# A change to a kernel

A Trainium2 kernel in Tile for eight cores. Each change is traced through the code before it is run; then its result is given, and at the end why.

## The inputs

From the reference program:

~~~python
kernel_name = 'mk_adaln_d1_jaxref_r4_0a29e5'
_drawn_inputs = setup_float32
def setup_float32(seed: int=0):
    np.random.seed(seed)
    _w = jnp.asarray
    def _L0_attn_setup():
        import jax, jax.numpy as jnp
        import numpy as np
        B, C, L = (64, 128, 1024)
        key = jax.random.key(0)
        x = jax.random.normal(key, (B, C, L), dtype=jnp.float32)
        return {'x': x}
    _L0_attn_in = _L0_attn_setup()
    def _L0_ffn_setup():
        import jax, jax.numpy as jnp
        import numpy as np
        D_MODEL = 1024
        D_FF = 2752
        key = jax.random.key(0)
        k1, k2, k3, k4 = jax.random.split(key, 4)
        x = jax.random.normal(k1, (2, 512, D_MODEL), dtype=jnp.float32)
        W_gate = jax.random.normal(k2, (D_FF, D_MODEL), dtype=jnp.float32) * D_MODEL ** (-0.5)
        W_up = jax.random.normal(k3, (D_FF, D_MODEL), dtype=jnp.float32) * D_MODEL ** (-0.5)
        W_down = jax.random.normal(k4, (D_MODEL, D_FF), dtype=jnp.float32) * D_FF ** (-0.5)
        return {'x': x, 'W_gate': W_gate, 'W_up': W_up, 'W_down': W_down}
    _L0_ffn_in = _L0_ffn_setup()
    _L0_c = _w((lambda *s: np.random.randn(*s).astype(np.float32) * 0.05)(2, 1024))
    _L0_wmod = _w((lambda *s: np.random.randn(*s).astype(np.float32) * 0.05)(1024, 6 * 1024) * 1024 ** (-0.5))
    _d = {'L0_attn_x': _L0_attn_in['x'], 'L0_ffn_W_gate': _L0_ffn_in['W_gate'], 'L0_ffn_W_up': _L0_ffn_in['W_up'], 'L0_ffn_W_down': _L0_ffn_in['W_down'], 'L0_c': _L0_c, 'L0_wmod': _L0_wmod}
    _x0 = _d['L0_attn_x']
    _d['L0_attn_x'] = jax.random.normal(jax.random.fold_in(jax.random.key(0), 1), (2, 2048, 1024), dtype=_x0.dtype)
    del _x0
    return _d
def setup_float32(seed=0):
    import zlib
    import numpy as np
    out = dict(_drawn_inputs(seed))
    spreads = {}
    factors = {}
    for name, (base, spread) in spreads.items():
        noise = np.random.default_rng([zlib.crc32(name.encode()), seed]).standard_normal(out[name].shape)
        drawn = base * np.exp(spread * noise) if base else spread * noise
        out[name] = jnp.asarray(drawn.astype(out[name].dtype))
    for name, factor in factors.items():
        out[name] = (out[name] * factor).astype(out[name].dtype)
    return out
def setup_inputs():
    return {k: jnp.asarray(v).astype(jnp.bfloat16) for k, v in setup_float32(0).items()}
~~~

## The kernel

This version passes the check below.

~~~python
import numpy as np
import concourse.bass as bass
import concourse.tile as tile
from concourse import mybir
from concourse.masks import make_identity
from concourse.replica_groups import get_cc_xor_peer_info
ALL = ("core_a", "core_b", "hbm")
BF = mybir.dt.bfloat16
F32 = mybir.dt.float32
ACTF = mybir.ActivationFunctionType
ALU = mybir.AluOpType
GROUPS = [list(range(8))]
NB = 8
NJ = 21
LEFT = 64
CHUNKS = [[0, 1], [2, 3, 4], [5, 6, 7, 8, 9], [10, 11, 12, 13, 14], [15, 16, 17, 18, 19, 20, 21]]
WDCH = [list(range(0, 11)), list(range(11, 22))]
def input_shard_spec():
    return {
        "L0_attn_x": (None, ALL, None),
        "L0_ffn_W_gate": (None, ALL),
        "L0_ffn_W_up": (None, ALL),
        "L0_ffn_W_down": (ALL, None),
    }
def kernel(tc, ins, outs):
    nc = tc.nc
    x_d = ins["L0_attn_x"]
    wg_d = ins["L0_ffn_W_gate"]
    wu_d = ins["L0_ffn_W_up"]
    wd_d = ins["L0_ffn_W_down"]
    c_d = ins["L0_c"]
    wm_d = ins["L0_wmod"]
    out = outs[0]
    sel_d = nc.inline_tensor(np.kron(np.eye(2), np.tile(np.eye(5), (8, 1))).astype(np.float32), name="sel_tab")
    hl_d = nc.inline_tensor(np.kron(np.eye(8), np.tile(np.eye(2), (2, 1))).astype(np.float32), name="hl_tab")
    big = tc.tile_pool(name="big", bufs=1)
    per = tc.tile_pool(name="per", bufs=1)
    wrk = tc.tile_pool(name="wrk", bufs=3)
    with big as big, per as per, wrk as wrk, tc.tile_pool(name="drp", bufs=1, space=bass.MemoryType.DRAM) as drp:
        A0 = 0
        B0 = 45056
        C0 = B0 + 47104
        D0 = C0 + 22528
        E0 = D0 + 5120
        F0 = E0 + 8192
        H20 = F0 + 11008
        X10 = H20 + 8192
        XK0 = X10 + 8192
        def tl(pool, shape, dt, name, **k):
            return pool.tile(shape, dt, name=name, **k)
        ch_cols = [sum(256 if j < NJ else 128 for j in ch) for ch in CHUNKS]
        ch_off = [A0, A0 + 8192, A0 + 20480, B0, B0 + 20480]
        st_off = [0, 1024, 2560, 5120, 7680]
        V, SC, GP, PE = nc.vector, nc.scalar, nc.gpsimd, nc.tensor
        SC.preload_act_table_set("natural_log_exp_and_others")
        c_sb = tl(per, [16, 128], BF, "c_sb")
        SC.dma_start(c_sb[:], c_d[:, :].rearrange("b (k p) -> (b k) p", p=128))
        sel = tl(per, [80, 10], F32, "sel")
        hl = tl(per, [32, 16], F32, "hl")
        selb = tl(per, [80, 10], BF, "selb")
        SC.dma_start(sel[:], sel_d[:, :])
        SC.dma_start(hl[:], hl_d[:, :])
        pid = nc.sync.partition_id()
        xs = tl(big, [128, 4, 1024], BF, "xs", offset=B0)
        for i in (0, 2, 1, 3):
            nc.sync.dma_start(xs[:, i, :], x_d[i // 2, (i % 2) * 128:(i % 2 + 1) * 128, :])
        wm = [tl(big, [128, 8, 384], BF, f"wm{h}", offset=B0 + 8192 + 6144 * h) for h in range(2)]
        def load_wm(h):
            for u in range(2):
                nc.sync.dma_start(
                    wm[h][:, 4 * u:4 * u + 4, :],
                    wm_d[512 * u:512 * (u + 1), bass.ds(pid * 384 + 3072 * h, 384)].rearrange("(k p) c -> p k c", p=128))
        NE = 5
        wgu_e = [tl(big, [128, NE * 128], BF, f"w_e{u}", offset=D0 + 2560 * u) for u in range(2)]
        LN = NJ - 2 * NE
        LR = NJ - NE
        w_c1 = [tl(big, [128, NE * 4, 32], BF, f"w_c1{u}", offset=B0 + 20480 + 1280 * u) for u in range(2)]
        w_lt = [tl(big, [128, LN * 4, 32], BF, f"w_lt{u}", offset=B0 + 23040 + 2816 * u) for u in range(2)]
        w_lf = [tl(big, [128, 2, 32], BF, f"w_lf{u}", offset=B0 + 28672 + 128 * u) for u in range(2)]
        wd_e = tl(big, [128, 4, NE * 32], BF, "wd_e", offset=C0 + 12288)
        wd_r = tl(big, [128, 4, LR * 32], BF, "wd_r", offset=C0 + 12288 + 1280)
        wd_lf = tl(big, [128, 4, 32], BF, "wd_lf", offset=C0 + 12288 + 5376)
        def load_early(j0, j1):
            for w_sb, w_d in zip(wgu_e, (wg_d, wu_d)):
                v = w_d[0:NE * 128, :].rearrange("(p j) d -> p j d", j=NE)
                nc.sync.dma_start(w_sb[:, j0 * 128:j1 * 128].rearrange("p (j d) -> p j d", d=128), v[:, j0:j1, :])
        def load_squares(w_sb, w_d, j0, j1):
            v = w_d[NE * 128:NJ * 128, :].rearrange("(h r) d -> h r d", h=32)
            for i in range(4):
                nc.sync.dma_start(w_sb[32 * i:32 * i + 32], v[:, 4 * (j0 - NE):4 * (j1 - NE), 32 * i:32 * i + 32])
        def load_late():
            for w_sb, w_d in zip(w_c1, (wg_d, wu_d)):
                load_squares(w_sb, w_d, NE, 2 * NE)
            for w_sb, w_f, w_d in zip(w_lt, w_lf, (wg_d, wu_d)):
                load_squares(w_sb, w_d, 2 * NE, NJ)
                v = w_d[NJ * 128:2752, :].rearrange("(n h) d -> h n d", h=32)
                for i in range(4):
                    nc.sync.dma_start(w_f[32 * i:32 * i + 32], v[:, :, 32 * i:32 * i + 32])
            for i in range(4):
                for w_sb, o, n in ((wd_e, 0, NE * 32), (wd_r, NE * 128, LR * 32)):
                    nc.sync.dma_start(w_sb[32 * i:32 * i + 32], wd_d[:, o + n * i:o + n * (i + 1)].rearrange("(q a) f -> a q f", a=32))
            for i in range(4):
                nc.sync.dma_start(wd_lf[32 * i:32 * i + 32],
                                  wd_d[:, 2688 + 32 * (i % 2):2720 + 32 * (i % 2)].rearrange("(q a) f -> a q f", a=32))
        load_wm(0)
        load_early(0, NE)
        load_wm(1)
        ident = tl(per, [128, 128], BF, "ident")
        make_identity(nc, ident[:])
        oh = tl(per, [128, 64], BF, "oh")
        V.memset(oh[:], 0.0)
        V.memset(oh[:, 31:32], 1.0)
        ones = tl(per, [128, 128], BF, "ones")
        V.memset(ones[:], 1.0 / 1024.0)
        cst = tl(per, [128, 4, 128], BF, "cst")
        V.memset(cst[:], 0.0)
        for g in range(4):
            V.memset(cst[32 * g:32 * g + 32, g, :], 1.0 / 32.0)
        idf = tl(per, [128, 128], F32, "idf")
        make_identity(nc, idf[:])
        cse = tl(per, [128, 4, 128], BF, "cse")
        GP.memset(cse[:], 0.0)
        msk = tl(per, [128, 2], F32, "msk")
        for g in range(4):
            q = slice(32 * g, 32 * g + 32)
            GP.tensor_copy(cse[q, g, :].rearrange("p (r c) -> p r c", c=32),
                           ident[q, 32 * g:32 * g + 32].rearrange("p (r c) -> p r c", r=1).to_broadcast([32, 4, 32]))
            GP.tensor_scalar(msk[q, 0:1], ident[q, 32 * g + g // 2:32 * g + g // 2 + 1], -1.0, None, op0=ALU.mult)
            GP.tensor_copy(msk[q, 1:2], ident[q, 32 * g + 2 + g // 2:32 * g + 3 + g // 2])
        epst = tl(per, [128, 1], F32, "epst")
        V.memset(epst[:], 1e-5)
        stage = [tl(big, [128, ch_cols[i]], BF, f"stage{i}", offset=F0 + st_off[i]) for i in range(5)]
        stage_d = [tl(per, [128, 11, 128], BF, f"stage_d{i}") for i in range(2)]
        x1T = tl(big, [128, NB, 512], BF, "x1T", offset=X10)
        h2 = tl(big, [128, NB, 512], BF, "h2", offset=H20)
        strow = tl(big, [128, 2, 256], BF, "strow", offset=B0 + 36864)
        K1 = tl(per, [128, 3, 8], F32, "K1")
        K2 = tl(per, [128, 3, 8], F32, "K2")
        K3 = tl(per, [128, 3, 8], F32, "K3")
        K4 = tl(per, [128, 3, 8], F32, "K4")
        AS = tl(per, [128, 8, 32], BF, "AS")
        GP.memset(AS[:], 0.0)
        GP.memset(K2[:, 2, :], 0.0)
        GP.memset(K3[:, 0, :], 0.0)
        def first_chunk(i, alloc):
            pt = alloc([128, 1024], BF, "ptw")
            for n, (j, u) in enumerate((j, u) for j in CHUNKS[i] for u in range(2)):
                PE.transpose(pt[:, 128 * n:128 * n + 128], wgu_e[u][:, j * 128:(j + 1) * 128], ident[:])
            return lambda ev, a, b: ev(stage[i][:, a:b], pt[:, a:b])
        def turn_w(i, part=None):
            js = [j for j in CHUNKS[i] if j < NJ]
            src = w_c1 if i == 2 else w_lt
            o = js[0] - (NE if i == 2 else 2 * NE)
            dst = stage[i][:, 0:len(js) * 256].rearrange("p (j u h n) -> p j u n h", u=2, n=4, h=32)
            for n in range(*(part or (0, 2 * len(js)))):
                u, q = n // len(js), n % len(js)
                V.transpose(dst[:, q, u], src[u][:, 4 * (o + q):4 * (o + q) + 4, :])
            if len(js) < len(CHUNKS[i]):
                for u in range(2):
                    V.transpose(stage[i][:, len(js) * 256 + 64 * u:len(js) * 256 + 64 * u + 64],
                                w_lf[u][:].rearrange("p n d -> p (n d)"))
        def turn_wd(js):
            for j in js:
                if j < NE:
                    V.transpose(stage_d[j // 11][:, j % 11, :], wd_e[:].rearrange("p q (h j) -> p j q h", j=NE)[:, j])
                elif j < NJ:
                    V.transpose(stage_d[j // 11][:, j % 11, :],
                                wd_r[:].rearrange("p q (h j n) -> p j q h n", h=8, n=4)[:, j - NE])
                else:
                    V.transpose(stage_d[j // 11][:, j % 11, :], wd_lf[:].rearrange("p q h -> p (q h)"))
        wgu = [None] * 5
        def send_chunk(i):
            wgu[i] = tl(big, [128, 8, ch_cols[i]], BF, f"wgu{i}", offset=ch_off[i])
            with tc.collective(replica_groups=GROUPS, shared_outs=[wgu[i][:]], sems=1, stream=f"w{i % 2}") as cc:
                inc = cc.remote_dma_broadcast_einops(wgu[i][:], stage[i][:], remote_sem=cc.sems[0], repeat="R p f -> S p R f")
                cc.wait_inc(cc.sems[0], inc, acquire=[wgu[i][:]])
        psA = tc.tile_pool(name="psA", bufs=1, space=bass.MemoryType.PSUM)
        ET = mybir.EngineType
        sched = tc.manual_schedule(engines={ET.PE, ET.DVE, ET.Activation, ET.Pool})
        sched.__enter__()
        with psA as ps:
            def trt(shape, dt, name):
                return tl(ps, shape, dt, name, tag="tr", bufs=2)
            def rowt(name):
                return tl(ps, [128, 512], F32, name, tag="row", bufs=2)
            def xbt(name, shape=(128, 512), dt=F32):
                return tl(ps, list(shape), dt, name, tag="xb", bufs=4)
            G0 = tl(per, [32, 384], F32, "modG0")
            open0 = tc.collective(replica_groups=GROUPS, shared_outs=[G0[:]], sems=1, stream="mod0")
            cc0 = open0.__enter__()
            z = tl(big, [128, 4, 1024], BF, "z", offset=B0 + 20480)
            mv = tl(per, [128, 4, 2], F32, "mv")
            rs = tl(per, [128, 4], F32, "rs")
            junk = tl(big, [128, 1024], BF, "junk", offset=C0 + 20480)
            nm = tl(per, [128, 2], F32, "nm")
            qaa = tl(big, [128, 2, 1024], BF, "qaa", offset=C0)
            qab = tl(big, [128, 2, 1024], BF, "qab", offset=C0 + 4096)
            qbb = tl(big, [128, 2, 1024], BF, "qbb", offset=C0 + 8192)
            st = [tl(per, [128, 2, 6], F32, f"st{i}") for i in range(4)]
            def bn(i, h):
                V.bn_stats(st[i][:, h, :], xs[:, i, 512 * h:512 * (h + 1)])
            def aggr(i):
                V.bn_aggr(mv[:, i, :], st[i][:].rearrange("p a b -> p (a b)"))
            def rstd(i, sc=1.0):
                SC.activation(rs[:, i:i + 1], mv[:, i, 1:2], ACTF.Ln, bias=epst[:], scale=sc)
                SC.activation(rs[:, i:i + 1], rs[:, i:i + 1], ACTF.Exp, scale=-0.5)
            def zap(i):
                V.tensor_scalar(z[:, i, :], xs[:, i, :], mv[:, i, 0:1], rs[:, i:i + 1], op0=ALU.subtract, op1=ALU.mult)
            sp = xbt("sp")
            seen = [0]
            def tsum(q, t, src):
                for g in range(4):
                    PE.matmul(sp[32 * g:32 * g + 32, 0:256], oh[:, 31 - q:63 - q], src[:, t, 256 * g:256 * (g + 1)],
                              start=(seen[0] == 0), stop=(seen[0] == 9), tile_position=(0, 32 * g), skip_group_check=True)
                seen[0] += 1
            cT = tl(per, [128, 16], F32, "cT")
            th = tl(per, [128, 16], F32, "th")
            scT = tl(per, [128, 2, 16], BF, "scT")
            ps_c = trt([128, 16], BF, "ps_c")
            PE.transpose(ps_c[:], c_sb[:], ident[0:16, 0:16])
            bn(0, 0)
            bn(0, 1)
            aggr(0)
            SC.activation(junk[:], xs[:, 2, :], ACTF.Copy, accum_out=nm[:, 0:1])
            rstd(0)
            SC.activation(th[:], ps_c[:], ACTF.Exp, scale=-1.0)
            bn(1, 0)
            V.tensor_scalar(nm[:, 1:2], nm[:, 0:1], -1.0 / 1024.0, None, op0=ALU.mult)
            V.tensor_scalar(mv[:, 2, 0:1], nm[:, 0:1], 1.0 / 1024.0, None, op0=ALU.mult)
            SC.activation(junk[:], xs[:, 2, :], ACTF.Square, bias=nm[:, 1:2], accum_out=mv[:, 2, 1:2])
            bn(1, 1)
            aggr(1)
            V.tensor_copy(cT[:], ps_c[:])
            GP.tensor_scalar(th[:], th[:], 1.0, None, op0=ALU.add)
            zap(0)
            V.reciprocal(th[:], th[:])
            GP.tensor_tensor(th[:], th[:], cT[:], op=ALU.mult)
            GP.tensor_copy(scT[:, 0, :], th[:])
            GP.tensor_tensor(scT[:, 1, :], th[:], scT[:, 0, :], op=ALU.subtract)
            rstd(2, 1.0 / 1024.0)
            rstd(1)
            bn(3, 0)
            zap(2)
            GP.tensor_tensor(qbb[:, 0, :], z[:, 2, :], z[:, 2, :], op=ALU.mult)
            bn(3, 1)
            aggr(3)
            zap(1)
            SC.activation(qaa[:, 0, :], z[:, 0, :], ACTF.Square)
            rstd(3)
            V.tensor_tensor(qab[:, 0, :], z[:, 0, :], z[:, 2, :], op=ALU.mult)
            zap(3)
            V.tensor_tensor(qab[:, 1, :], z[:, 1, :], z[:, 3, :], op=ALU.mult)
            SA, CA, GA = range(3)
            scv = scT[:].rearrange("p u (b k) -> p (u b) k", k=8)
            def mod_rows(h, copy):
                pm = rowt(f"pm{h}")
                for k in range(8):
                    for g in range(4):
                        PE.matmul(pm[32 * g:32 * g + 4, 0:96], scv[:, :, k], wm[h][:, k, 96 * g:96 * (g + 1)], start=(k == 0), stop=(k == 7),
                                  tile_position=(0, 32 * g), skip_group_check=True)
                row = tl(per, [4, 384], (F32, BF)[h], f"modrow{h}")
                parts = [lambda g=g, copy=copy: (copy or V.tensor_copy)(row[:, 96 * g:96 * g + 96], pm[32 * g:32 * g + 4, 0:96]) for g in range(4)]
                if copy is None:
                    return row, parts
                for f in parts:
                    f()
                return row
            def mod_send(h, row):
                if h == 0:
                    inc = cc0.remote_dma_broadcast_einops(G0[:], row[:], remote_sem=cc0.sems[0], repeat="R b f -> S (R b) f")
                    cc0.wait_inc(cc0.sems[0], inc, acquire=[G0[:]])
                    open0.__exit__(None, None, None)
                    return G0
                G = tl(per, [32, 384], BF, f"modG{h}")
                with tc.collective(replica_groups=GROUPS, shared_outs=[G[:]], sems=1, stream=f"mod{h}") as cc:
                    inc = cc.remote_dma_broadcast_einops(G[:], row[:], remote_sem=cc.sems[0], repeat="R b f -> S (R b) f")
                    cc.wait_inc(cc.sems[0], inc, acquire=[G[:]])
                return G
            hlb = tl(per, [32, 16], BF, "hlb")
            def mod_mm(h, G, alloc):
                pc = alloc(f"pc{h}")[:, 0:48].rearrange("p (j c) -> p j c", j=3)
                for j in range(3):
                    PE.matmul(pc[:, j, :], G[:, j * 128:(j + 1) * 128], (hl, hlb)[h][:], start=True, stop=True)
                return pc
            def mod_take(h, pc):
                m = tl(per, [128, 2, 3, 8], F32, f"mod{h}")
                for b in range(2):
                    V.tensor_copy(
                        m[:, b].rearrange("p c k -> p (c k)").rearrange("p (r j) -> p r j", j=3),
                        pc.rearrange("p j (r b) -> p b r j", b=2)[:, b])
                return m
            za, zb = z[:, 0:2, :], z[:, 2:4, :]
            ptz = {}
            def z_tr(blk, alloc=None):
                pt = trt([128, 2, 512], BF, "ptz") if alloc is None else alloc("ptz", [128, 2, 512], BF)
                for u in range(2):
                    for i in range(4):
                        PE.transpose(pt[:, u, i * 128:(i + 1) * 128], z[:, i, (blk + u) * 128:(blk + u + 1) * 128], ident[:])
                ptz[blk] = pt
            warm = trt([128, 512], F32, "warm")
            for _ in range(44):
                PE.matmul(warm[:, 0:128], ident[:], ident[:], start=True, stop=True)
            QAA, QAB, QBB, QZA, QZB = range(5)
            tsum(QZA, 0, za)
            tsum(QZB, 0, zb)
            mod_send(0, mod_rows(0, SC.copy))
            SC.activation(qaa[:, 1, :], z[:, 1, :], ACTF.Square)
            V.tensor_tensor(qbb[:, 1, :], z[:, 3, :], z[:, 3, :], op=ALU.mult)
            tsum(QAA, 0, qaa)
            tsum(QZA, 1, za)
            ev0, ev1 = [first_chunk(i, lambda sh, dt, nm: tl(ps, sh, dt, nm, tag="xb", bufs=4)) for i in range(2)]
            tsum(QAB, 0, qab)
            tsum(QBB, 0, qbb)
            tsum(QZB, 1, zb)
            z_tr(6)
            z_tr(0)
            tsum(QAB, 1, qab)
            tsum(QAA, 1, qaa)
            tsum(QBB, 1, qbb)
            ev0(V.tensor_copy, 0, ch_cols[0])
            ev1(V.tensor_copy, 0, ch_cols[1])
            V.tensor_copy(selb[:], sel[:])
            GP.tensor_copy(hlb[:], hl[:])
            SC.copy(strow[:, 0, :], sp[:, 0:256])
            pc0 = mod_mm(0, G0, rowt)
            V.tensor_tensor(strow[:, 1, :], sp[:, 0:256], strow[:, 0, :], op=ALU.subtract)
            stG = [tl(big, [80, 512], BF, f"stG{x}", offset=E0 + 1024 * x) for x in range(2)]
            with tc.collective(replica_groups=GROUPS, shared_outs=[q[:] for q in stG], sems=1, stream="stat") as cc:
                inc = 0
                for g in range(4):
                    inc += cc.remote_dma_broadcast_einops(
                        stG[g // 2][40 * (g % 2):40 * (g % 2) + 40, :], strow[32 * g:32 * g + 5].rearrange("p u f -> p (u f)"),
                        remote_sem=cc.sems[0], repeat="R q f -> S (R q) f")
                cc.wait_inc(cc.sems[0], inc, acquire=[q[:] for q in stG])
            def clamp(eng, dst, src, shape, fill=()):
                m = tl(wrk, shape, F32, "cl_m", tag="cl_m")
                s = tl(wrk, shape, F32, "cl_s", tag="cl_s")
                fill = iter(fill)
                eng.scalar_tensor_tensor(m[:], src, -1.0, src, op0=ALU.mult, op1=ALU.max)
                next(fill, lambda: None)()
                eng.tensor_scalar(m[:], m[:], 0.25, None, op0=ALU.max)
                eng.tensor_scalar(s[:], src, 0.0, 2.0, op0=ALU.is_ge, op1=ALU.mult)
                next(fill, lambda: None)()
                eng.scalar_tensor_tensor(dst, s[:], -1.0, m[:], op0=ALU.add, op1=ALU.mult)
                next(fill, lambda: None)()
            NP = 4
            dg = tl(big, [128, 2, NB, 128], BF, "dg", offset=B0 + 8192)
            xb = [None] * NB
            def base_x(k):
                xb[k] = trt([128, 512], F32, f"xb{k}") if k in (6, 7) else (rowt if k in (4, 5) else xbt)(f"xb{k}")
                for i in range(4):
                    PE.matmul(xb[k][:, i * 128:(i + 1) * 128], xs[:, i, k * 128:(k + 1) * 128], ident[:], start=(i == 0), stop=False,
                              skip_group_check=True)
            def base_g(k):
                for b in range(2):
                    PE.matmul(xb[k][:, 256 * b:256 * (b + 1)], dg[:, b, k, :], hT[:, k, 256 * b:256 * (b + 1)], start=False,
                              stop=(k >= 6), skip_group_check=True)
            mod = mod_take(0, pc0)
            row1, rp = mod_rows(1, None)
            z_tr(2, xbt)
            z_tr(4, xbt)
            for k in (0, 1):
                base_x(k)
            A1 = tl(per, [128, 2, 8], F32, "A1")
            V.tensor_scalar(A1[:], mod[:, :, CA, :], 1.0, None, op0=ALU.add)
            g1 = tl(per, [128, 2, 8], F32, "g1")
            gg = tl(per, [128, 2, 8], F32, "gg")
            clamp(V, g1[:], mod[:, :, GA, :], [128, 2, 8], rp[:3])
            V.tensor_scalar(gg[:], g1[:], 2.0, None, op0=ALU.mult)
            rp[3]()
            Aa, Ab, sa_, sb_ = A1[:, 0, :], A1[:, 1, :], mod[:, 0, SA, :], mod[:, 1, SA, :]
            GP.tensor_tensor(K1[:, 0, :], Aa, Aa, op=ALU.mult)
            GP.tensor_tensor(K1[:, 1, :], Aa, Ab, op=ALU.mult)
            GP.tensor_tensor(K1[:, 2, :], Ab, Ab, op=ALU.mult)
            GP.tensor_tensor(K2[:, 1, :], Aa, sb_, op=ALU.mult)
            GP.tensor_tensor(K3[:, 1, :], Ab, sa_, op=ALU.mult)
            hT = tl(big, [128, NB, 512], BF, "hT", offset=B0 + 28672)
            Dt = tl(big, [128, NB, 256], BF, "Dt", offset=C0 + 12288)
            def h_half(blk, u, eng=SC, bs=(0, 1)):
                if blk not in ptz:
                    z_tr(blk)
                pt, k = ptz[blk], blk + u
                for b in bs:
                    hs = slice(256 * b, 256 * b + 256)
                    if eng is SC:
                        SC.activation(hT[:, k, hs], pt[:, u, hs], ACTF.Identity, bias=mod[:, b, SA, k:k + 1], scale=A1[:, b, k:k + 1])
                    else:
                        V.tensor_scalar(hT[:, k, hs], pt[:, u, hs], A1[:, b, k:k + 1], mod[:, b, SA, k:k + 1],
                                        op0=ALU.mult, op1=ALU.add)
            def h_blocks(blk, eng):
                for u in range(2):
                    h_half(blk, u, eng)
            def dmake(k):
                V.tensor_tensor(Dt[:, k, :], hT[:, k, 256:512], hT[:, k, 0:256], op=ALU.subtract)
            def dgmake(eng, k):
                eng.tensor_tensor(dg[:, :, k, :], ident[:].rearrange("p (b c) -> p b c", b=1).to_broadcast([128, 2, 128]),
                                  gg[:, :, k:k + 1].to_broadcast([128, 2, 128]), op=ALU.mult)
            V.scalar_tensor_tensor(K2[:, 0, :], Aa, 2.0, sa_, op0=ALU.mult, op1=ALU.mult)
            V.scalar_tensor_tensor(K3[:, 2, :], Ab, 2.0, sb_, op0=ALU.mult, op1=ALU.mult)
            V.scalar_tensor_tensor(K4[:, 0, :], sa_, 2048.0, sa_, op0=ALU.mult, op1=ALU.mult)
            V.scalar_tensor_tensor(K4[:, 1, :], sa_, 2048.0, sb_, op0=ALU.mult, op1=ALU.mult)
            V.scalar_tensor_tensor(K4[:, 2, :], sb_, 2048.0, sb_, op0=ALU.mult, op1=ALU.mult)
            h_blocks(6, SC)
            h_half(0, 0, V)
            G1 = mod_send(1, row1)
            dgmake(GP, 0)
            send_chunk(0)
            for k in (6, 1, 2):
                dgmake(GP, k)
            for k in (7, 4, 3, 5):
                dgmake(GP, k)
            pq = rowt("ps_q")
            ps_q = pq[:, 0:40].rearrange("p (q k) -> p q k", k=8)
            E = tl(per, [128, 2, 2, 8], F32, "E")
            for _ in range(8):
                PE.matmul(pq[:, 128:256], ident[:], ident[:], start=True, stop=True)
            for x in range(2):
                for w in range(2):
                    for u in range(2):
                        PE.matmul(ps_q[:, :, 4 * x + w:4 * x + w + 3:2].rearrange("p q i -> p i q"),
                                  stG[x][:, 256 * u + 128 * w:256 * u + 128 * w + 128], selb[:], start=(u == 0), stop=(u == 1))
            h_half(2, 0)
            h_half(2, 1)
            T = tl(per, [128, 3, 3, 8], F32, "T")
            S3 = tl(per, [128, 3, 8], F32, "S3")
            M = tl(per, [128, 2, 8], F32, "M")
            A2 = tl(per, [128, 2, 8], F32, "A2")
            SB, CB, GB = range(3)
            kap = tl(per, [128, 2, 8], F32, "kap")
            h_half(0, 1, V, (0,))
            V.tensor_tensor(T[:, 0], ps_q[:, 0:3, :], K1[:], op=ALU.mult)
            for t, (q, K) in enumerate(((QZA, K2), (QZB, K3))):
                V.tensor_tensor(T[:, 1 + t], K[:], ps_q[:, q:q + 1, :].to_broadcast([128, 3, 8]), op=ALU.mult)
            V.tensor_tensor(T[:, 0], T[:, 0], K4[:], op=ALU.add)
            V.tensor_tensor(T[:, 1], T[:, 1], T[:, 2], op=ALU.add)
            h_half(0, 1, V, (1,))
            V.tensor_tensor(S3[:], T[:, 0], T[:, 1], op=ALU.add)
            V.tensor_tensor(M[:], S3[:, 0:2, :], S3[:, 1:3, :], op=ALU.max)
            V.tensor_tensor(E[:, 0], S3[:, 0:2, :], M[:], op=ALU.subtract)
            V.tensor_tensor(E[:, 1], S3[:, 1:3, :], M[:], op=ALU.subtract)
            SC.activation(E[:], E[:], ACTF.Exp, scale=float(2048.0 ** -0.5))
            h_blocks(4, SC)
            for k in (4, 5, 6, 7):
                GP.tensor_tensor(Dt[:, k, :], hT[:, k, 256:512], hT[:, k, 0:256], op=ALU.subtract)
            send_chunk(1)
            base_x(6)
            base_g(0)
            base_g(6)
            base_x(7)
            base_g(1)
            base_x(2)
            base_g(2)
            pc1 = mod_mm(1, G1, rowt)
            base_g(7)
            base_x(4)
            dmake(0)
            V.tensor_tensor(M[:], E[:, 0], E[:, 1], op=ALU.add)
            V.reciprocal(M[:], M[:])
            dmake(1)
            V.tensor_tensor(M[:], M[:], g1[:], op=ALU.mult)
            V.tensor_tensor(kap[:, 0, :], E[:, 1, 0, :], M[:, 0, :], op=ALU.mult)
            V.scalar_tensor_tensor(kap[:, 1, :], E[:, 0, 1, :], -1.0, M[:, 1, :], op0=ALU.mult, op1=ALU.mult)
            dk = tl(big, [128, 2, 6, 128], BF, "dk", offset=C0)
            def dkmake(k):
                for b in range(2):
                    V.tensor_scalar(dk[:, b, k, :], ident[:], kap[:, b, k:k + 1], None, op0=ALU.mult)
            def kapply(k):
                for b in range(2):
                    PE.matmul(xb[k][:, 256 * b:256 * (b + 1)], dk[:, b, k, :], Dt[:, k, :], start=False, stop=True,
                              skip_group_check=True)
                SC.copy(x1T[:, k, :], xb[k][:])
            def stt(k):
                for b in range(2):
                    V.scalar_tensor_tensor(x1T[:, k, 256 * b:256 * (b + 1)], Dt[:, k, :], kap[:, b, k:k + 1],
                                           xb[k][:, 256 * b:256 * (b + 1)], op0=ALU.mult, op1=ALU.add)
            sqs = {k: tl(big, [128, 512], BF, f"sq{k}", offset=C0 + 4096 + 1024 * k) for k in range(8)}
            def square(eng, k):
                if eng is SC:
                    SC.activation(sqs[k][:], x1T[:, k, :], ACTF.Square)
                else:
                    eng.tensor_tensor(sqs[k][:], x1T[:, k, :], x1T[:, k, :], op=ALU.mult)
            sumn = [0]
            def sums(w, k):
                src = (x1T[:, k, :], sqs[k][:])[w]
                for g in range(4):
                    PE.matmul(ps_s[w][32 * g:32 * g + 32, 0:128], ones[:, 0:32], src[:, 128 * g:128 * g + 128],
                              start=(sumn[0] % NB == 0), stop=(sumn[0] % NB == NB - 1), tile_position=(0, 32 * g), skip_group_check=True)
                sumn[0] += 1
            a2x = tl(big, [128, NB, 512], BF, "a2x", offset=B0 + 37888)
            def scale(k):
                for b in range(2):
                    hs = slice(256 * b, 256 * b + 256)
                    V.tensor_scalar(a2x[:, k, hs], x1T[:, k, hs], A2[:, b, k:k + 1], None, op0=ALU.mult)
            korder = [0, 1, 2, 3, 6, 4, 5, 7]
            def raw(k):
                for g in range(4):
                    PE.matmul(pr[g][:], wgu[0][:, k, 128 * g:128 * (g + 1)], a2x[:, k, :], start=(k == korder[0]), stop=False,
                              skip_group_check=True)
            dkmake(0)
            kapply(0)
            base_g(4)
            dkmake(1)
            kapply(1)
            base_x(3)
            base_g(3)
            square(GP, 0)
            dmake(2)
            dkmake(2)
            mod2 = mod_take(1, pc1)
            kapply(2)
            square(GP, 1)
            dmake(3)
            dkmake(3)
            kapply(3)
            V.tensor_scalar(A2[:], mod2[:, :, CB, :], 1.0, None, op0=ALU.add)
            base_x(5)
            base_g(5)
            scale(0)
            dkmake(4)
            dkmake(5)
            pr = [xbt(f"pr{g}") for g in range(4)]
            square(SC, 2)
            raw(0)
            kapply(4)
            kapply(5)
            scale(1)
            raw(1)
            square(SC, 3)
            stt(6)
            square(SC, 4)
            scale(2)
            stt(7)
            square(SC, 6)
            square(SC, 5)
            V.tensor_copy(AS[:, :, 0:2].rearrange("p k b -> p b k"), A2[:])
            V.tensor_copy(AS[:, :, 2:4].rearrange("p k b -> p b k"), mod2[:, :, SB, :])
            ps_s = [rowt("ps_m"), rowt("ps_s")]
            raw(2)
            scale(3)
            square(V, 7)
            raw(3)
            for w in range(2):
                for k in (0, 1, 2, 3, 4, 6, 5, 7):
                    sums(w, k)
            pas = trt([128, 128], F32, "pas")
            for k in range(NB):
                for g in range(4):
                    PE.matmul(pas[32 * g:32 * g + 32, :], AS[:, k, :], wgu[0][:, k, 128 * g:128 * (g + 1)],
                              start=(k == 0), stop=(k == NB - 1), tile_position=(0, 32 * g), skip_group_check=True)
            scale(6)
            scale(4)
            scale(5)
            scale(7)
            load_late()
            mean = tl(big, [128, 512], BF, "mean", offset=C0 + 18432)
            rst = tl(big, [128, 512], BF, "rst", offset=C0 + 19456)
            Rm = tl(big, [128, 512], BF, "Rm", offset=C0 + 20480)
            msq = tl(per, [128, 128], F32, "msq")
            sgm = tl(per, [128, 128], F32, "sgm")
            r0 = tl(per, [128, 128], F32, "r0")
            sml = tl(per, [128, 3, 128], BF, "sml")
            def spread(alloc, nm_, table, i):
                pb = alloc(nm_)
                for g in range(4):
                    PE.matmul(pb[:, 128 * g:128 * g + 128], table[:, g, :], sml[:, i, :],
                              start=(g == 0), stop=(g == 3), skip_group_check=True)
                return pb
            def trf(n):
                return trt([128, 512], F32, n)
            def xm(k, eng=V):
                eng.tensor_tensor(h2[:, k, :], x1T[:, k, :], mean[:], op=ALU.subtract)
            SC.activation(msq[:], ps_s[0][:, 0:128], ACTF.Square)
            turn_w(2, (0, 3))
            V.tensor_copy(sml[:, 0, :], ps_s[0][:, 0:128])
            V.tensor_scalar(r0[:], ps_s[0][:, 0:128], msk[:, 0:1], None, op0=ALU.mult)
            V.tensor_tensor(msq[:], ps_s[1][:, 0:128], msq[:], op=ALU.subtract)
            turn_w(2, (3, 8))
            SC.activation(msq[:], msq[:], ACTF.Ln, bias=epst[:])
            SC.activation(sml[:, 1, :], msq[:], ACTF.Exp, scale=-0.5)
            SC.activation(sgm[:], msq[:], ACTF.Exp, scale=0.5)
            pb0 = spread(trf, "ps_b0", cst, 0)
            SC.copy(mean[:], pb0[:])
            asb = tl(per, [128, 128], BF, "asb")
            SC.copy(asb[:], pas[:])
            raw(6)
            V.scalar_tensor_tensor(sml[:, 2, :], sgm[:], msk[:, 1:2], r0[:], op0=ALU.mult, op1=ALU.add)
            turn_w(2, (8, 9))
            for k in (6, 7):
                xm(k, GP)
            for k in range(2):
                xm(k)
            turn_w(2, (9, 10))
            send_chunk(2)
            for k in range(2, 6):
                xm(k)
            pb1 = spread(rowt, "ps_b1", cst, 1)
            SC.copy(rst[:], pb1[:])
            raw(4)
            pbr = spread(rowt, "ps_br", cse, 2)
            SC.copy(Rm[:], pbr[:])
            raw(5)
            raw(7)
            for g in range(4):
                PE.matmul(pr[g][:], asb[32 * g:32 * g + 32, :], Rm[32 * g:32 * g + 32, :], start=False, stop=True,
                          tile_position=(32 * g, 0), skip_group_check=True)
            g2 = tl(per, [128, 2, 8], F32, "g2")
            g2r = tl(per, [16, 128], F32, "g2r")
            gbd = drp.tile([2, 1024], F32, name="gbd")
            def aff(k):
                eng = GP if k in (2, 4, 6) else V
                eng.tensor_scalar(h2[:, k, 0:256], h2[:, k, 0:256], A2[:, 0, k:k + 1], mod2[:, 0, SB, k:k + 1], op0=ALU.mult, op1=ALU.add)
            for k in range(NB):
                V.tensor_tensor(h2[:, k, :], h2[:, k, :], rst[:], op=ALU.mult)
                SC.activation(h2[:, k, 256:512], h2[:, k, 256:512], ACTF.Identity, bias=mod2[:, 1, SB, k:k + 1], scale=A2[:, 1, k:k + 1])
                if k:
                    aff(k - 1)
            aff(NB - 1)
            actvs = [tl(big, [128, 12, 512], BF, "actv0", offset=C0), tl(big, [128, 10, 512], BF, "actv1", offset=C0 + 12288)]
            def actv(j):
                return actvs[0][:, j, :] if j < 12 else actvs[1][:, j - 12, :]
            for j in range(2):
                tg = tl(wrk, [128, 512], F32, "tg", tag="tg", bufs=2)
                V.tensor_tensor(tg[:], pr[2 * j][:], rst[:], op=ALU.mult)
                sg = tl(wrk, [128, 512], BF, "sg", tag="t512", bufs=5)
                SC.activation(sg[:], tg[:], ACTF.Silu)
                tu = tl(wrk, [128, 512], F32, "tg", tag="tg", bufs=2)
                V.tensor_tensor(tu[:], pr[2 * j + 1][:], rst[:], op=ALU.mult)
                V.tensor_tensor(actv(j), tu[:], sg[:], op=ALU.mult)
        psB = tc.tile_pool(name="psB", bufs=1, space=bass.MemoryType.PSUM, reuse_waits="tile")
        with psB as ps:
            nmm = [0]
            tags = [("mc", 2), ("mc", 2), ("mb", 2), ("mb", 2)] + [("ma", 4)] * 4
            for tg_, bf_ in (("ma", 4), ("mb", 2), ("mc", 2)):
                tl(ps, [128, 512], F32, f"{tg_}_first", tag=tg_, bufs=bf_)
            def mmt(name, shape=(128, 512), dt=F32):
                tag, bufs = tags[nmm[0] % 8]
                nmm[0] += 1
                return tl(ps, list(shape), dt, name, tag=tag, bufs=bufs)
            x1k = tl(big, [128, 4, 1024], BF, "x1k", offset=XK0)
            y = tl(big, [128, 4, 4, NB, 32], BF, "y", offset=B0 + 37888)
            def residual(k):
                V.transpose(y[:, :, :, k, :].rearrange("p n t d -> p t n d"), x1T[:, k, :])
            def residual_move():
                for i in range(4):
                    for n in range(4):
                        nc.sync.dma_start(
                            x1k[32 * n:32 * n + 32].rearrange("p t (k i d) -> p (t k) i d", i=4, d=32)[:, :, i, :],
                            y[32 * i:32 * i + 32, n].rearrange("p t k d -> p (t k) d"))
            def wcol(j):
                for i, ch in enumerate(CHUNKS):
                    if j in ch:
                        return wgu[i], (j - ch[0]) * 256
            gb = tl(big, [128, 2, 1024], F32, "gb", offset=E0)
            def gate_rows():
                pgt = mmt("pgt", (16, 128))
                PE.matmul(pgt[:], g2[:].rearrange("p b k -> p (b k)"), idf[:], start=True, stop=True)
                V.tensor_copy(g2r[:], pgt[:])
                nc.sync.dma_start(gbd[:].rearrange("b (k p) -> (b k) p", p=128), g2r[:])
                for b in range(2):
                    nc.sync.dma_start(gb[:, b, :], gbd[b:b + 1, :].to_broadcast([128, 1024]))
            extra = {4: [lambda k=k: residual(k) for k in range(4)], 5: [*[lambda k=k: residual(k) for k in range(4, 8)], residual_move],
                     3: [lambda: turn_w(3), lambda: send_chunk(3)],
                     7: [lambda: turn_w(4), lambda: send_chunk(4)],
                     8: [lambda: turn_wd(range(0, 6))], 9: [lambda: turn_wd(range(6, 11))],
                     10: [lambda: turn_wd(range(11, 17))], 11: [lambda: turn_wd(range(17, 22))],
                     12: [lambda: clamp(V, g2[:], mod2[:, :, GB, :], [128, 2, 8])], 13: [gate_rows]}
            groups = [[j] for j in range(2, NJ)]
            def leftover():
                wt, o = wcol(21)
                pl = mmt("pl")
                for r in range(NB):
                    PE.matmul(pl[:], wt[:, r, o:o + 128], h2[:, r, :], start=(r == 0), stop=(r == 7))
                sg = tl(wrk, [128, 512], BF, "sg", tag="t512", bufs=5)
                up = tl(wrk, [64, 512], BF, "up", tag="up", bufs=1)
                SC.activation(sg[0:64, :], pl[0:64, :], ACTF.Silu)
                SC.copy(up[:], pl[64:128, :])
                V.tensor_tensor(actv(21)[0:64], up[:], sg[0:64, :], op=ALU.mult)
                SC.copy(actv(21)[64:128], actv(21)[0:64])
            for grp in groups:
                if grp[0] == NJ - 1:
                    leftover()
                pg = {}
                for j in grp:
                    pg[j] = (mmt("pg"), mmt("pu"))
                for r in range(NB):
                    for j in grp:
                        wt, o = wcol(j)
                        PE.matmul(pg[j][0][:], wt[:, r, o:o + 128], h2[:, r, :], start=(r == 0), stop=(r == 7))
                        PE.matmul(pg[j][1][:], wt[:, r, o + 128:o + 256], h2[:, r, :], start=(r == 0), stop=(r == 7))
                for j in grp:
                    sg = tl(wrk, [128, 512], BF, "sg", tag="t512", bufs=5)
                    SC.activation(sg[:], pg[j][0][:], ACTF.Silu)
                    V.tensor_tensor(actv(j), pg[j][1][:], sg[:], op=ALU.mult)
                for f in extra.get(grp[-1], ()):
                    f()
            wd = [tl(big, [128, 8, 11, 128], BF, f"wd{i}", offset=A0 + 22528 * i) for i in range(2)]
            with tc.collective(replica_groups=GROUPS, shared_outs=[wd[0][:], wd[1][:]], sems=2, stream="wd") as cc:
                incs = []
                for i in range(2):
                    incs.append(cc.remote_dma_broadcast_einops(
                        wd[i][:].rearrange("p r a b -> p r (a b)"), stage_d[i][:].rearrange("p a b -> p (a b)"),
                        remote_sem=cc.sems[i], repeat="R p f -> S p R f"))
                for i in range(2):
                    cc.wait_inc(cc.sems[i], incs[i], acquire=[wd[i][:]])
            pieces = [(t, h * 512, 512) for t in range(4) for h in range(2)]
            pieces = pieces[:-1] + [(3, 512, 256), (3, 768, 256)]
            obs = []
            off = 0
            pos = {}
            def leftovers(ids):
                for i in ids:
                    pos[i] = mmt("po")
                for i in ids:
                    t, d0_, w = pieces[i]
                    p = slice(64 * (i % 2), 64 * (i % 2) + 64)
                    PE.matmul(pos[i][:, 0:w], actv(21)[p, t * 128:(t + 1) * 128], wd[1][p, d0_ // 128:(d0_ + w) // 128, 10, :],
                              start=True, stop=False, tile_position=(64 * (i % 2), 0), skip_group_check=True)
            leftovers(range(6))
            for i, (t, d0_, w) in enumerate(pieces):
                if i == 3:
                    leftovers(range(6, len(pieces)))
                b = t // 2
                ds = slice(d0_, d0_ + w)
                po = pos[i]
                for j in range(NJ):
                    PE.matmul(po[:, 0:w], actv(j)[:, t * 128:(t + 1) * 128],
                              wd[j // 11][:, d0_ // 128:(d0_ + w) // 128, j % 11, :], start=False, stop=(j == NJ - 1),
                              skip_group_check=True)
                ob = tl(big, [128, w], BF, f"ob{len(obs)}", offset=F0 + off)
                off += 2 * w
                tmp = tl(wrk, [128, 512], BF, "tmp", tag="t512", bufs=5)
                V.tensor_tensor(tmp[:, 0:w], po[:, 0:w], gb[:, b, ds], op=ALU.mult)
                V.tensor_tensor(ob[:], tmp[:, 0:w], x1k[:, t, ds], op=ALU.add)
                obs.append(ob)
            sched.__exit__(None, None, None)
            rec_off = [B0 + 7168 * i for i in range(6)] + [H20, X10, X10 + 3584]
            recs = [tl(big, [128, 7, w], BF, f"rec{i}", offset=rec_off[i]) for i, (_, _, w) in enumerate(pieces)]
            with tc.collective(replica_groups=GROUPS, shared_outs=[q[:] for q in recs], sems=len(recs), stream="out") as cc:
                for arm in tc.SwitchCoreId(engines=[ET.Pool, ET.SP], n=128):
                    rank = arm.logical % 8
                    chip = arm.logical - rank
                    if rank:
                        peer = get_cc_xor_peer_info(arm.logical, rank)
                        for i, ob in enumerate(obs):
                            cc.remote_dma(recs[i][:, rank - 1, :], ob[:], remote_sem=cc.sems[i], pid=peer.peer_pid,
                                          routing_id=peer.peer_routing_id, dma_engine_mask=peer.peer_dma_mask)
                    else:
                        cc.wait_entry_barrier(synchronizes=[])
                        inc = sum(get_cc_xor_peer_info(chip + q, q).peer_dma_mask.bit_count() for q in range(1, 8))
                        for i, (t, d0_, w) in enumerate(pieces):
                            ov = out[t // 2].rearrange("(r t p) d -> t p r d", r=8, t=2)[t % 2][:, :, d0_:d0_ + w]
                            cc.wait_inc(cc.sems[i], inc, acquire=[recs[i][:]])
                            nc.sync.dma_start(ov[:, 0, :], obs[i][:])
                            nc.sync.dma_start(ov[:, 1:8, :], recs[i][:])
~~~

## The check

Each version is built for the chip and then run in the instruction-level simulator with its race detector on. The run must end, and the outputs must be finite and agree with the reference within bounds. A version can fail by a data race, a semaphore race, a deadlock, NaN or inf, wrong values, a read of memory that it has not written, or a refusal by the build. The simulator fills memory that was never written with NaN and refuses most reads of bytes that still belong to an earlier tile. Tile gives a tile its slot at its first write; tiles of one tag take their slots in the order in which the code first writes them, while other ready work may be reordered; a deadlock over slots is found when the kernel is built. The race detector takes semaphore waits and drains, with what follows from them, as order. Queue order serves between TensorE's matmuls and transposes, except in the row-tile case below; on another engine it does not order a compute instruction's write after an earlier compute instruction's read, whatever the distance. It also counts as data races, when nothing orders them, two engines on one PSUM bank and 32-partition quadrant, reads included; two matmuls from different row tiles of one tiling mode into one bank and quadrant; and two Pool instructions in which different Q7 cores both read or both write the same 16 partitions, the cores being counted from each operand's start partition. A wait on an engine's compute instruction covers its earlier compute instructions. Most reads of SBUF or PSUM bytes last written under another tensor's name are refused, padding included.

## Change 1, to the kernel above

~~~diff
--- before.py
+++ after.py
@@ -135,13 +135,14 @@
         h2 = tl(big, [128, NB, 512], BF, "h2", offset=H20)
         strow = tl(big, [128, 2, 256], BF, "strow", offset=B0 + 36864)
         K1 = tl(per, [128, 3, 8], F32, "K1")
-        K2 = tl(per, [128, 3, 8], F32, "K2")
-        K3 = tl(per, [128, 3, 8], F32, "K3")
-        K4 = tl(per, [128, 3, 8], F32, "K4")
+        K23 = tl(per, [128, 2, 3, 8], F32, "K23")
+        K2, K3 = K23[:, 0], K23[:, 1]
+        T = tl(per, [128, 4, 3, 8], F32, "T")
+        K4 = T[:, 3]
         AS = tl(per, [128, 8, 32], BF, "AS")
         GP.memset(AS[:], 0.0)
-        GP.memset(K2[:, 2, :], 0.0)
-        GP.memset(K3[:, 0, :], 0.0)
+        GP.memset(K23[:, 0, 2, :], 0.0)
+        GP.memset(K23[:, 1, 0, :], 0.0)
         def first_chunk(i, alloc):
             pt = alloc([128, 1024], BF, "ptw")
             for n, (j, u) in enumerate((j, u) for j in CHUNKS[i] for u in range(2)):
@@ -282,12 +283,15 @@
                 for j in range(3):
                     PE.matmul(pc[:, j, :], G[:, j * 128:(j + 1) * 128], (hl, hlb)[h][:], start=True, stop=True)
                 return pc
-            def mod_take(h, pc):
+            def mod_take(h, pc, now=True):
                 m = tl(per, [128, 2, 3, 8], F32, f"mod{h}")
-                for b in range(2):
-                    V.tensor_copy(
-                        m[:, b].rearrange("p c k -> p (c k)").rearrange("p (r j) -> p r j", j=3),
-                        pc.rearrange("p j (r b) -> p b r j", b=2)[:, b])
+                parts = [lambda b=b: V.tensor_copy(
+                    m[:, b].rearrange("p c k -> p (c k)").rearrange("p (r j) -> p r j", j=3),
+                    pc.rearrange("p j (r b) -> p b r j", b=2)[:, b]) for b in range(2)]
+                if not now:
+                    return m, parts
+                for f in parts:
+                    f()
                 return m
             za, zb = z[:, 0:2, :], z[:, 2:4, :]
             ptz = {}
@@ -405,10 +409,12 @@
             G1 = mod_send(1, row1)
             dgmake(GP, 0)
             send_chunk(0)
-            for k in (6, 1, 2):
+            for k in (6, 1, 2, 7):
                 dgmake(GP, k)
-            for k in (7, 4, 3, 5):
-                dgmake(GP, k)
+            def dmake_p(k):
+                GP.tensor_tensor(Dt[:, k, :], hT[:, k, 256:512], hT[:, k, 0:256], op=ALU.subtract)
+            def dg1(b, k):
+                V.tensor_scalar(dg[:, b, k, :], ident[:], gg[:, b, k:k + 1], None, op0=ALU.mult)
             pq = rowt("ps_q")
             ps_q = pq[:, 0:40].rearrange("p (q k) -> p q k", k=8)
             E = tl(per, [128, 2, 2, 8], F32, "E")
@@ -421,7 +427,9 @@
                                   stG[x][:, 256 * u + 128 * w:256 * u + 128 * w + 128], selb[:], start=(u == 0), stop=(u == 1))
             h_half(2, 0)
             h_half(2, 1)
-            T = tl(per, [128, 3, 3, 8], F32, "T")
+            dmake_p(2)
+            for k in (3, 5):
+                dgmake(GP, k)
             S3 = tl(per, [128, 3, 8], F32, "S3")
             M = tl(per, [128, 2, 8], F32, "M")
             A2 = tl(per, [128, 2, 8], F32, "A2")
@@ -429,37 +437,41 @@
             kap = tl(per, [128, 2, 8], F32, "kap")
             h_half(0, 1, V, (0,))
             V.tensor_tensor(T[:, 0], ps_q[:, 0:3, :], K1[:], op=ALU.mult)
-            for t, (q, K) in enumerate(((QZA, K2), (QZB, K3))):
-                V.tensor_tensor(T[:, 1 + t], K[:], ps_q[:, q:q + 1, :].to_broadcast([128, 3, 8]), op=ALU.mult)
-            V.tensor_tensor(T[:, 0], T[:, 0], K4[:], op=ALU.add)
-            V.tensor_tensor(T[:, 1], T[:, 1], T[:, 2], op=ALU.add)
-            h_half(0, 1, V, (1,))
-            V.tensor_tensor(S3[:], T[:, 0], T[:, 1], op=ALU.add)
+            V.tensor_tensor(T[:, 1:3], K23[:], ps_q[:, 3:5, :].rearrange("p (t r) k -> p t r k", r=1).to_broadcast([128, 2, 3, 8]), op=ALU.mult)
+            dg1(0, 4)
+            V.tensor_reduce(S3[:].rearrange("p q k -> p (q k)"), T[:].rearrange("p t q k -> p (q k) t"), axis=mybir.AxisListType.X, op=ALU.add)
+            dg1(1, 4)
             V.tensor_tensor(M[:], S3[:, 0:2, :], S3[:, 1:3, :], op=ALU.max)
             V.tensor_tensor(E[:, 0], S3[:, 0:2, :], M[:], op=ALU.subtract)
             V.tensor_tensor(E[:, 1], S3[:, 1:3, :], M[:], op=ALU.subtract)
+            h_half(0, 1, V, (1,))
             SC.activation(E[:], E[:], ACTF.Exp, scale=float(2048.0 ** -0.5))
             h_blocks(4, SC)
             for k in (4, 5, 6, 7):
-                GP.tensor_tensor(Dt[:, k, :], hT[:, k, 256:512], hT[:, k, 0:256], op=ALU.subtract)
+                dmake_p(k)
             send_chunk(1)
             base_x(6)
             base_g(0)
             base_g(6)
+            pcr = rowt("pc1")
+            base_x(4)
+            pc1 = mod_mm(1, G1, lambda _: pcr)
+            base_x(2)
+            base_g(2)
             base_x(7)
             base_g(1)
-            base_x(2)
-            base_g(2)
-            pc1 = mod_mm(1, G1, rowt)
             base_g(7)
-            base_x(4)
+            base_g(4)
+            V.tensor_tensor(M[:], E[:, 0], E[:, 1], op=ALU.add)
             dmake(0)
-            V.tensor_tensor(M[:], E[:, 0], E[:, 1], op=ALU.add)
             V.reciprocal(M[:], M[:])
             dmake(1)
             V.tensor_tensor(M[:], M[:], g1[:], op=ALU.mult)
+            mod2, takes = mod_take(1, pc1, False)
+            takes[0]()
             V.tensor_tensor(kap[:, 0, :], E[:, 1, 0, :], M[:, 0, :], op=ALU.mult)
             V.scalar_tensor_tensor(kap[:, 1, :], E[:, 0, 1, :], -1.0, M[:, 1, :], op0=ALU.mult, op1=ALU.mult)
+            takes[1]()
             dk = tl(big, [128, 2, 6, 128], BF, "dk", offset=C0)
             def dkmake(k):
                 for b in range(2):
@@ -498,21 +510,18 @@
                               skip_group_check=True)
             dkmake(0)
             kapply(0)
-            base_g(4)
             dkmake(1)
             kapply(1)
             base_x(3)
             base_g(3)
             square(GP, 0)
-            dmake(2)
+            V.tensor_scalar(A2[:], mod2[:, :, CB, :], 1.0, None, op0=ALU.add)
             dkmake(2)
-            mod2 = mod_take(1, pc1)
             kapply(2)
             square(GP, 1)
             dmake(3)
             dkmake(3)
             kapply(3)
-            V.tensor_scalar(A2[:], mod2[:, :, CB, :], 1.0, None, op0=ALU.add)
             base_x(5)
             base_g(5)
             scale(0)
~~~

### Trace

1. Hunks, in order.
 - K2 and K3 become views of one tile `K23` [128,2,3,8]. `T` grows to [128,4,3,8] and moves up, and `K4 = T[:, 3]`. Both memsets are re-addressed.
 - `mod_take` can return its two copies as closures.
 - Pool builds dg blocks 6, 1, 2, 7, later 3 and 5. `dmake_p` and `dg1` are new.
 - `dmake_p(2)` follows `h_half(2, ·)`, and the old `T` goes.
 - The statistics use one four-dimensional product and a `tensor_reduce`. `dg1(0, 4)` and `dg1(1, 4)` are interleaved, and the last `h_half(0, 1, V, (1,))` comes later.
 - PE order becomes base_x(6), g0, g6, x4, pc1, x2, g2, x7, g1, g7, g4. The `row` tag sees xb4 before pc1.
 - The mod2 copies move to either side of the two kap operations.
 - The old base_g(4), dmake(2), `mod_take` and A2 places are removed or moved.

2. Does every byte of `K23` have a writer before the product? K2: row 0 by `V.scalar_tensor_tensor(K2[:, 0, :]...`, row 1 by `GP.tensor_tensor(K2[:, 1, :]...`, row 2 by `GP.memset(K23[:, 0, 2, :], 0.0)`. K3: row 0 by `GP.memset(K23[:, 1, 0, :], 0.0)`, row 1 by Pool, row 2 by Vector. Six of six rows are written, all under the name K23. The Pool writes all start at partition 0, so one Q7 core serves each group of 16 partitions throughout.

3. Is `T` full when reduced? `T[:, 0]` takes ps_q[:, 0:3]*K1, `T[:, 1:3]` takes the new product, and `T[:, 3]` holds K4, whose three rows Vector wrote earlier (2048·sa·sa, 2048·sa·sb, 2048·sb·sb). Nothing else writes slice 3. `p t q k -> p (q k) t` has step 1 count 24, then step 24 count 4, so each output sums T0+T1+T2+K4. The old code formed (T0+K4)+(T1+T2), which is the same sum up to fp32 rounding. The output S3 is F32 with 24 elements, so low-precision accumulation does not arise.

4. Is the product legal and correctly indexed? `ps_q[:, 3:5, :]` holds QZA=3 and QZB=4. After the split, t steps 8 count 2, r broadcasts with step 0 count 3, and k steps 1 count 8. t=0 pairs K2 with QZA and t=1 pairs K3 with QZB, as the removed loop did. The pattern has three free dimensions beside the partitions, and the Trainium skill's page on DVE scalar operands gives the tensor-tensor layout as three 3-D patterns. Partitions come from a separate channel count, so it fits. One input is in PSUM and the other in SBUF, within the one-PSUM-input rule. T is in SBUF.

5. Are all dg blocks built once? Pool makes 0, then 6, 1, 2, 7, then 3, 5. Vector makes block 4 for b=0 and b=1. That is eight blocks. `dg1` computes ident times the per-partition `gg[:, b, k:k + 1]`, F32, as `dkmake` does with kap. gg is written before. base_g(4) reads `dg[:, b, 4, :]` later and needs hT[4] from `h_blocks(4, SC)`, which waits only for the transposes and earlier ScalarE work.

6. Is Dt complete? Vector makes 0, 1, 3; Pool makes 2, 4, 5, 6, 7. `dmake_p(2)` reads both halves of hT[:, 2], written by `h_half(2, 0)`, which is blk+u=2 with both b. The removed `dmake(2)` is thus covered before `kapply(2)`. Dt starts at C0+12288, just where qbb ends (C0+8192+4096), so an earlier first write meets no live neighbour. The late tile wd_e is written only in `load_late`, which follows in code.

7. Row tag, two slots. First writes in code order: pm0, pc0, pm1, ps_q, xb4, pc1, xb5, ps_m, ps_s, ps_b1, ps_br. `pcr = rowt("pc1")` is only the tile() call; its first write is in `mod_mm`, after `base_x(4)`.
 - xb4 takes the slot of pm1, whose four readers `rp[:3]` and `rp[3]()` are early on Vector.
 - pc1 takes the slot of ps_q. Its readers are the two T products, ahead of everything on Vector that needs pc1.
 - xb5 then needs a slot while xb4 is live until `kapply(4)`, which PE issues after `base_x(5)`. Does xb5 have to wait for xb4? Strict rotation would send it there and deadlock. But slots come from a free pool, and pc1's readers `takes[0]()` and `takes[1]()` stand on Vector before `dkmake(0)`. So pc1's slot is free for xb5 without kapply(4).
 - ps_m and ps_s follow kapply(4) and kapply(5).

8. Is there a cycle through the earlier takes? Vector halts at `takes[0]()` until pc1 lands. PE reaches pc1 after base_x(6), base_g(0), base_g(6) and base_x(4). These need ptz6 read by ScalarE, hT0 and hT6, dg 0 and 6 and pm1 free; none needs a Vector instruction behind takes[0]. pc1 also needs G1, whose send `mod_send(1, row1)` precedes send_chunk(0) on every core and depends on row1 copies done early. kap needs the Exp, which follows E on Vector, before the takes. No cycle closes.

9. tr and xb tags. xb7 needs ptz0, whose last reader is the moved `h_half(0, 1, V, (1,))`, still on Vector before the Exp's consumers; PE now reaches base_x(7) after pc1, and that read lies before takes[0]. base_g(1) follows base_x(7) in code and needs that same half. xb2 waits for ptz2, read by `h_half(2, ·)`; xb3 waits for ptz4, read by `h_blocks(4, SC)`. The xb order 0, 1, 2, 3, pr is unchanged.

10. Accumulation flags: base_x(4) starts with `start=(i == 0)` in a bank of its own. pc1's starts clear another bank. So base_g(4), issued after pc1, still adds to xb4. kapply(4) closes it.

11. mod2: A2 now reads CB after both takes and before `scale(0)`. `aff`, AS and clamp read it later. The lambdas bind b by default argument, so both halves are copied. New Vector neighbours share only tracked tiles (M, S3, E, T), and Tile adds their waits.

12. Space: K23 is 192 bytes, the same as K2 plus K3, and T's 384 replaces 288 plus 96. No growth.

13. Weighing: no unwritten byte, wrong index, unordered access or illegal operand appeared. The riskiest new access is xb5's slot in the two-slot row tag after the swap of xb4 and pc1; `takes[1]()` ahead of `base_x(5)` frees one, given the free pool. The smaller residue is the builder's taste for the three-dimensional broadcast. The forecast is a pass.

Verdict before the run: it passes the check (chance of passing: 86 in 100).

### Result

The version passed the check.

## Why change 1 passed

A near version read memory that it had not written, or went out of bounds:

~~~text
concourse.bass_interp.WorkerFailure: Worker process crashed during simulation: 1 (exit code 1), 2 (exit code 1), 3 (exit code 1), 4 (exit code 1), 5 (exit code 1), 6 (exit code 1), 7 (exit code 1), 8 (exit code 1)
Worker 1 raised RuntimeError: Attempt to read data for sbuf tensor hT_521 (id: 73) accessed memory that's uninitialized
(The other workers' errors are in this exception's `raised`, and on stderr.)
~~~

From that version to this one:

~~~diff
--- before.py
+++ after.py
@@ -414,7 +414,4 @@
             def dmake_p(k):
                 GP.tensor_tensor(Dt[:, k, :], hT[:, k, 256:512], hT[:, k, 0:256], op=ALU.subtract)
-            dmake_p(2)
-            for k in (3, 5):
-                dgmake(GP, k)
             def dg1(b, k):
                 V.tensor_scalar(dg[:, b, k, :], ident[:], gg[:, b, k:k + 1], None, op0=ALU.mult)
@@ -431,4 +428,7 @@
             h_half(2, 0)
             h_half(2, 1)
+            dmake_p(2)
+            for k in (3, 5):
+                dgmake(GP, k)
             S3 = tl(per, [128, 3, 8], F32, "S3")
             M = tl(per, [128, 2, 8], F32, "M")
~~~

The easiest place to break was the subtraction moved ahead of the other differences on Pool. `dmake_p(2)` reads `hT[:, k, 256:512]` and `hT[:, k, 0:256]` for k = 2, and both halves are written only by `h_half(2, 0)`, where blk+u = 2 and b runs over 0 and 1. In this version the call stands after `h_half(2, 0)` and `h_half(2, 1)`, so a recorded writer precedes the read and Tile makes Pool wait for ScalarE.

In the near version `dmake_p(2)` stood directly after its `def`, ahead of those two calls. The earlier code had filled hT blocks 6, 7 and 0 only, so the read of block 2 had no earlier writer to wait for. The message says so: a read of tensor `hT_521` "accessed memory that's uninitialized". It names no instruction, but the Pool read of block 2 is the only hT read that the two versions place differently, and with it moved below its writer the version passes. The dgmake calls for 3 and 5 moved too, but they read ident and gg. The rule comes from the code: dependencies follow the order in which accesses are written, so a read written before its producer waits for nothing.

On a chip. No chip run of this version is shown, and a pass in the simulator leaves that open.

The trace in hindsight. The forecast was right, and step 6 decided it: "written by `h_half(2, 0)`, which is blk+u=2 with both b".

Step 9 holds when recounted: tr takes ps_c, warm, ptz6, ptz0, xb6, xb7 in two slots, so xb6 follows ptz6 and xb7 follows ptz0, whose last read does stand before takes[0] on Vector.



Step 7 rested on "slots come from a free pool"; the build passed, which settles that doubt. Step 4's legality of the four-dimensional product is settled for the build and simulator.

To carry over. When a read is hoisted to an earlier place on another engine, find the call that writes exactly that block and check that it is written above the read, since Tile orders a read only behind writes already traced.
